# A change to a kernel

A Trainium2 kernel in raw Bass. Each change is traced through the code before it is run; then its result is given, and at the end why.

## The inputs

From the reference program:

~~~python
kernel_name = 'mk_conv_preact_d2_conv_nhwc384_r4_81de7d'
_drawn_inputs = setup_inputs
def setup_inputs(seed: int=0):
    np.random.seed(seed)
    _w = jnp.asarray
    def _rec_inputs():
        import jax
        import jax.numpy as jnp
        _gk = jax.random.key(seed)
        x = -0.0001476 + 0.9999 * jax.random.normal(jax.random.fold_in(_gk, 1), (32, 56, 56, 96), jnp.float32)
        return x
    x = _rec_inputs()
    def _L0_conv_setup():
        import jax, jax.numpy as jnp
        import numpy as np
        B, H, W, C = (32, 56, 56, 96)
        HEADS, K, PAD, STRIDE = (12, 3, 1, 2)
        KK = K * K
        key = jax.random.key(seed)
        ks = jax.random.split(key, 5)
        x = jax.random.normal(ks[0], (B, H, W, C), jnp.float32)
        W_v = jax.random.normal(ks[1], (C, C), jnp.float32) / np.float32(np.sqrt(C))
        W_a = jax.random.normal(ks[2], (C, KK * KK * HEADS), jnp.float32) / np.float32(np.sqrt(C))
        b_a = jnp.zeros((KK * KK * HEADS,), jnp.float32)
        W_o = jax.random.normal(ks[3], (C, C), jnp.float32) / np.float32(np.sqrt(C))
        b_o = jnp.zeros((C,), jnp.float32)
        return {'x': x, 'W_v': W_v, 'W_a': W_a, 'b_a': b_a, 'W_o': W_o, 'b_o': b_o}
    _L0_conv_all = _L0_conv_setup()
    _L0_conv_in = {k: v for k, v in _L0_conv_all.items() if k in ('W_v', 'W_a', 'b_a', 'W_o', 'b_o')}
    del _L0_conv_all
    def _L1_conv_setup():
        import jax, jax.numpy as jnp
        import numpy as np
        from jax import lax
        key = jax.random.key(seed)
        k1, k2 = jax.random.split(key)
        x = jax.random.normal(k1, (16, 28, 28, 96), dtype=jnp.float32)
        w = jax.random.normal(k2, (3, 3, 96, 1), dtype=jnp.float32)
        return {'x': x, 'w': w}
    _L1_conv_all = _L1_conv_setup()
    _L1_conv_in = {k: v for k, v in _L1_conv_all.items() if k in ('w',)}
    del _L1_conv_all
    return {'x': x, 'L0_conv_W_v': _L0_conv_in['W_v'], 'L0_conv_W_a': _L0_conv_in['W_a'], 'L0_conv_b_a': _L0_conv_in['b_a'], 'L0_conv_W_o': _L0_conv_in['W_o'], 'L0_conv_b_o': _L0_conv_in['b_o'], 'L1_conv_w': _L1_conv_in['w']}
def setup_inputs(seed=0):
    import zlib
    import numpy as np
    out = dict(_drawn_inputs(seed))
    spreads = {'L0_conv_b_a': (0.0, 0.58), 'L0_conv_b_o': (0.0, 0.1)}
    factors = {}
    for name, (base, spread) in spreads.items():
        noise = np.random.default_rng([zlib.crc32(name.encode()), seed]).standard_normal(out[name].shape)
        drawn = base * np.exp(spread * noise) if base else spread * noise
        out[name] = jnp.asarray(drawn.astype(out[name].dtype))
    for name, factor in factors.items():
        out[name] = (out[name] * factor).astype(out[name].dtype)
    return out
~~~

## The kernel

This version passes the check below.

~~~python
import concourse.bass as bass
from concourse import mybir
from contextlib import ExitStack
BATCH, SIDE, CH = 32, 56, 96
HEADS, DIM, TAPS = 12, 8, 3
GROUP = 3
WIN = SIDE // 2
GRID = WIN + 1
PIX = SIDE * SIDE
PAD_P = SIDE + 2
PAD_V = SIDE + 3
TP, TT = 112, PIX // 112
HALF = WIN // 2
UNIT = HALF * WIN
ROWS = (HALF + 1, HALF)
PIX0 = (0, SIDE // 2 - 1)
PIXN = (SIDE // 2 + 2, SIDE // 2 + 1)
V_ROWS = 2 * (HALF - 1) + 5
KK = TAPS * TAPS
QN = KK * HEADS
PN = TAPS * HEADS
CHUNK = 448
SCALE = float(DIM) ** -0.5
AXIS = {
    0: [(0, [(0, 1, 0)]), (1, [(0, 1, 1)]), (2, [(0, 1, 2)])],
    1: [(0, [(0, 2, 0)]), (1, [(0, 2, 1)]), (2, [(0, 2, 2), (1, 0, 0)]), (3, [(1, 0, 1)]), (4, [(1, 0, 2)])],
}
CLASSES = [(1, 1), (1, 0), (0, 1), (0, 0)]
TERMS = [(c, rv, cv, [(r, cols[0], TAPS if len(cols) == 2 else cols[0][1]) for r in rows])
         for c, (pr, pc) in enumerate(CLASSES) for rv, rows in AXIS[pr] for cv, cols in AXIS[pc]]
SLOTS = len(TERMS) // 2
LAST = [max(n for n, t in enumerate(TERMS) if t[0] == c) // 2 for c in range(4)]
BODY = 2 * SLOTS
LAG = 3
PRODUCTS = 4
V_CUTS = ((0, 8, 16, 23, 30), (0, 8, 15, 22, 29))
PARTS = 2
STACKED = PARTS * (TAPS + 1) * HEADS
SELS = TAPS + 1
PART_UP = 4096.0
V, LOG, IN, OUT, GA, GB = "values", "logits", "in", "out", "mean", "variance"
MAX, SUM, INV = "maximum", "sum", "inverse"
SUB, MUL, LOW = "less the maximum", "times the inverse", "second part"
EXP, UP, HIGH = "exponential", "scaled up", "first part"
AT = {
    "not pre": (0, 24, 28, 31, 34, 37, 41, 44, 47, 50, 53, 56),
    V: ((32, 33, 34, 35), (64, 64, 65, 66)),
    LOG: ((16, 17, 18, 19, 20, 21, 22, 23, 24), (42, 43, 45, 46, 48, 49, 51, 52, 54)),
    IN: (7, 8, 10, 10, 11, 11, 11),
    OUT: (57, 58, 59, 60, 61, 62, 63),
    GA: (12, 6),
    GB: (14, 10),
    "gn scale": (14, 10),
    "squares": (12, 6),
    "pooled": (12, 38),
    "pool normed": (14, 40),
    MAX: ((25, 26, 26, 27), (56, 57, 57, 58)),
    SUB: ((28, 29, 30, 31, 32, 33, 34, 35, 36), (59, 59, 60, 61, 62, 63, 64, 65, 66)),
    EXP: ((31, 34, 37), (62, 65, 67)),
    SUM: ((38, 39, 39, 40), (68, 69, 70, 71)),
    INV: ((41, 42), (72, 73)),
    UP: ((42,), (74,)),
    MUL: ((43, 43, 44, 45, 46, 47, 51, 52, 53), (75, 75, 76, 77, 78, 79, 83, 84, 85)),
    HIGH: ((46, 49, 53), (78, 81, 85)),
    LOW: ((48, 49, 50, 54, 55, 56, 57, 58, 59), (80, 81, 82, 86, 87, 88, 89, 90, 91)),
    "normed": (18, 36),
    "start x1": 4,
    "start acc": 3,
    "rimmed": 12,
    "taps": (*range(13, 25), *range(28, 38), *range(42, 56)),
}
PRE = [g for g in range(BODY)
       if TERMS[2 * (g % SLOTS)][0] == TERMS[2 * (g % SLOTS) + 1][0] and g not in AT["not pre"]]
assert len(AT["taps"]) == 4 * KK
def pieces(*kinds):
    return sorted([(at % BODY, at // BODY, kind, h, n) for kind in kinds for h in range(2)
                   for n, at in enumerate(AT[kind][h])], key=lambda p: p[0])
USES = sorted(pieces(V, LOG) + [(at, 0, kind, g, 0) for kind in (GA, GB) for g, at in enumerate(AT[kind])]
              + [(at, 0, kind, 0, n) for kind in (IN, OUT) for n, at in enumerate(AT[kind])], key=lambda p: p[0])
assert len(USES) % 2 == 0
SOFT = pieces(MAX, SUM, INV)
FINE = pieces(SUB, MUL, LOW)
SMOOTH = pieces(EXP, UP, HIGH)
def done(listed, home, *what):
    n = next(n for n, p in enumerate(listed) if p[2:] == what)
    return upto(len(listed), home + listed[n][1], n + 1)
def upto(per_body, i, n):
    return (i + 1) * per_body + n
def build_program(nc, x, W_v, W_a, b_a, W_o, b_o, w_conv, ident, group, select, out):
    F32, F16 = mybir.dt.float32, mybir.dt.float16
    ALU, ACT, AX = mybir.AluOpType, mybir.ActivationFunctionType, mybir.AxisListType
    ctx = ExitStack()
    with ctx:
        def sb(name, shape, dt=F32):
            return ctx.enter_context(nc.sbuf_tensor(name, shape, dt))
        def sem(name):
            return ctx.enter_context(nc.semaphore(name))
        idn = sb("idn", [TP, TP])
        grp = sb("grp", [CH, CH])
        sel = sb("sel", [STACKED, SELS, CH], F16)
        wv = sb("wv", [CH, CH])
        wo = sb("wo", [CH, CH])
        wa = sb("wa", [CH, KK, KK, HEADS])
        ba = sb("ba", [QN, KK])
        bo = sb("bo", [CH, 1])
        wc = sb("wc", [CH, KK])
        sg = sb("sg", [CH, KK])
        sg2 = sb("sg2", [CH, KK])
        half_neg = sb("half_neg", [CH, 1])
        eps = sb("eps", [CH, 1])
        quarter = sb("quarter", [CH, 1])
        tok_in = sb("tok_in", [TP, TT, CH])
        tok_out = sb("tok_out", [TP, 2, 4, CH])
        X0 = sb("X0", [CH, PIX])
        XN = sb("XN", [CH, PIXN[0], SIDE])
        X1 = sb("X1", [CH, SIDE, SIDE])
        ACC = sb("ACC", [CH, SIDE, SIDE])
        XP = sb("XP", [CH, PAD_P, PAD_P])
        VAL = [sb(f"VAL{h}", [CH, V_ROWS, PAD_V]) for h in range(2)]
        pc = sb("pc", [CH, PIXN[0], WIN])
        pooled = sb("pooled", [CH, ROWS[0], WIN])
        att = [sb(f"att{h}", [QN, KK, ROWS[h] * WIN]) for h in range(2)]
        top = [sb(f"top{h}", [QN, ROWS[h] * WIN]) for h in range(2)]
        parts = [sb(f"part{p}", [QN, KK, ROWS[0], GRID], F16) for p in range(PARTS)]
        stack = [sb(f"stack{h}", [STACKED, TAPS, KK, HALF + 1, GRID], F16) for h in range(2)]
        prod = sb("prod", [CH, PRODUCTS, 2, UNIT])
        sums = sb("sums", [CH, 2, 7])
        squares = sb("squares", [CH, 2, 2])
        spill = sb("spill", [CH, 7])
        nmean = sb("nmean", [CH, 2])
        gvar = sb("gvar", [CH, 2])
        gve = sb("gve", [CH, 2])
        rstd = sb("rstd", [CH, 2])
        rstd_4 = sb("rstd_4", [CH, 1])
        shift = sb("shift", [CH, 2])
        bc = [ctx.enter_context(nc.psum_tensor(f"bc{b}", [128, 2, 512], F32)) for b in range(2)]
        acc = [ctx.enter_context(nc.psum_tensor(f"acc{b}", [128, 512], F32)) for b in range(2)]
        side = [ctx.enter_context(nc.psum_tensor(f"side{b}", [128, 512], F32)) for b in range(2)]
        weights_in = sem("weights_in")
        weights_up = sem("weights_up")
        pads_zero = sem("pads_zero")
        bcast_full = sem("bcast_full")
        prod_ready = sem("prod_ready")
        summed = sem("summed")
        y_added = sem("y_added")
        side_full = sem("side_full")
        side_read = sem("side_read")
        xn_ready = sem("xn_ready")
        pool_step = sem("pool_step")
        pool_normed = sem("pool_normed")
        soft_step = sem("soft_step")
        fine_step = sem("fine_step")
        smooth_step = sem("smooth_step")
        pre_added = sem("pre_added")
        stacked = [sem(f"stacked{h}") for h in range(2)]
        gn_square = sem("gn_square")
        gn_scale = sem("gn_scale")
        acc_init = sem("acc_init")
        x1_init = sem("x1_init")
        xp_ready = sem("xp_ready")
        tapped = sem("tapped")
        x_in = sem("x_in")
        y_out = [sem(f"y_out{b}") for b in range(2)]
        N_W = 8 + KK
        N_PADS = 10
        RESTACK = 16 * 4 * PARTS * TAPS // 2
        x_v = x.rearrange("b h w c -> b (h w) c").rearrange("b (p t) c -> b p t c", t=TT)
        out_v = out.rearrange("b h w c -> b (h w) c").rearrange("b (p t) c -> b p t c", t=TT)
        X0t = X0[:, :].rearrange("c (p t) -> c t p", t=TT)
        ACCf = ACC[:, :, :].rearrange("c h w -> c (h w)")
        ACCt = ACCf.rearrange("c (p t) -> c t p", t=TT)
        X0i = X0[:, :].rearrange("c (h w) -> c h w", w=SIDE)
        wa_in = X1[:, :, :].rearrange("c h w -> c (h w)")[:, 0:KK * QN]
        def a4(h):
            return att[h][:, :, :].rearrange("r k (i j) -> r k i j", j=WIN)
        def use_on(use, s1, s2, cv):
            _, late, kind, which, _ = use
            if kind == OUT or (kind in (GA, GB) and which == 1):
                return cv
            return s2 if late else s1
        def chunks(kind, g):
            return 1 if g else (7 if kind == GA else 2)
        def store_no(i, k):
            return 16 * ((4 - k % 2) * (i - 1) + k // 2 + 1)
        def until(eng, sm, value):
            if not isinstance(value, int) or value > 0:
                eng.wait_ge(sm, value)
        def skip(eng, sm, n=1):
            eng.drain().then_inc(sm, n)
        def steps(eng, body):
            body(-1, True, False, False)
            body(0, True, True, False)
            with eng.Fori(1, BATCH - 1) as i:
                body(i, True, True, True)
            body(BATCH - 1, False, True, True)
            body(BATCH, False, False, True)
        block = ctx.enter_context(nc.Block())
        @block.sync
        def _(sp):
            for dst, src in ((idn[:, :], ident), (grp[:, :], group), (wv[:, :], W_v), (wo[:, :], W_o),
                             (bo[:, :], b_o.rearrange("(c o) -> c o", o=1)),
                             (wa_in, W_a)):
                sp.dma_start(dst, src).then_inc(weights_in, 16)
            sp.dma_start(tok_in[0:STACKED, 0:SELS, :], select).then_inc(weights_in, 16)
            ba_v = b_a.rearrange("(n q k) -> q n k", n=HEADS, q=KK)
            for q in range(KK):
                sp.dma_start(ba[q * HEADS:(q + 1) * HEADS, :], ba_v[q]).then_inc(weights_in, 16)
            sp.dma_start(wc[:, :], w_conv).then_inc(weights_in, 16)
            for b in range(2):
                sp.sem_inc(y_out[b], 16)
            sp.wait_ge(weights_up, 2)
            def restack(home, h):
                for p, (sm, pieces, last) in enumerate(((smooth_step, SMOOTH, (HIGH, h, 2)), (fine_step, FINE, (LOW, h, KK - 1)))):
                    until(sp, sm, done(pieces, home, *last))
                    for q in range(TAPS):
                        sp.dma_start(stack[h][p * PN:(p + 1) * PN, q, :, 0:ROWS[h], :],
                                     parts[p][q * PN:(q + 1) * PN, :, 0:ROWS[h], :]).then_inc(stacked[h], 16)
                        row = PARTS * PN + p * HEADS
                        n = ROWS[h] * GRID - 1
                        sp.dma_start(
                            stack[h][row:row + HEADS, q].rearrange("r (a b) i j -> r a b (i j)", b=TAPS)[:, :, 2, 0:n],
                            parts[p][q * PN:q * PN + HEADS].rearrange("r (a b) i j -> r a b (i j)", b=TAPS)[:, :, 0, 1:n + 1],
                        ).then_inc(stacked[h], 16)
            def body(i, s1, s2, cv):
                if s1:
                    until(sp, side_full, done(USES, i - 1, IN, 0, 6))
                    sp.dma_start(tok_in[:, :, :], x_v[i + 1]).then_inc(x_in, 16)
                if s2:
                    restack(i - 1, 1)
                if s1:
                    restack(i, 0)
            steps(sp, body)
            for b in range(2):
                sp.wait_ge(y_out[b], store_no(BATCH + 1, b))
        @block.gpsimd
        def _(pool):
            nc.gpsimd.memset(half_neg[:, :], -0.5).then_inc(pads_zero, 1)
            nc.gpsimd.memset(quarter[:, :], 0.25).then_inc(pads_zero, 1)
            nc.gpsimd.memset(eps[:, :], 1e-5).then_inc(pads_zero, 1)
            nc.gpsimd.memset(XP[:, :, :], 0.0).then_inc(pads_zero, 1)
            for h in range(2):
                nc.gpsimd.memset(VAL[h][:, :, :], 0.0).then_inc(pads_zero, 1)
                nc.gpsimd.memset(stack[h][:, :, :, :, :], 0.0).then_inc(pads_zero, 1)
            for p in range(PARTS):
                nc.gpsimd.memset(parts[p][:, :, :, :], 0.0).then_inc(pads_zero, 1)
            pool.wait_ge(pads_zero, N_PADS)
            def pooling(i, h):
                n = 0 if h == 0 else 2
                until(pool, side_read, done(USES, i, IN, 0, 6))
                until(pool, pool_step, upto(4, i, n))
                r0 = 2 * (HALF if h else 0)
                nr = 2 * min(ROWS[h], WIN)
                xv = X0i[:, r0:r0 + nr, :].rearrange("c r (w two) -> c r w two", two=2)
                nc.gpsimd.tensor_tensor(pc[:, 0:nr, :], xv[:, :, :, 0], xv[:, :, :, 1],
                                        ALU.add).then_inc(pool_step, 1)
                until(pool, pool_step, upto(4, i, n + 1))
                until(pool, side_full, done(USES, i if h else i - 1, LOG, 1 - h, KK - 1))
                pv = pc[:, 0:nr, :].rearrange("c (r two) w -> c r two w", two=2)
                nc.gpsimd.tensor_tensor(pooled[:, 0:ROWS[h], :], pv[:, :, 0, :], pv[:, :, 1, :],
                                        ALU.add).then_inc(pool_step, 1)
            def fine(home, what, h, k):
                if what == SUB:
                    if k == 0:
                        until(pool, soft_step, done(SOFT, home, MAX, h, 3))
                    nc.gpsimd.tensor_tensor(att[h][:, k, :], att[h][:, k, :], top[h][:, :],
                                            ALU.subtract).then_inc(fine_step, 1)
                elif what == MUL:
                    if k == 0:
                        until(pool, smooth_step, done(SMOOTH, home, UP, h, 0))
                    nc.gpsimd.tensor_tensor(att[h][:, k, :], att[h][:, k, :], top[h][:, :],
                                            ALU.mult).then_inc(fine_step, 1)
                else:
                    until(pool, smooth_step, done(SMOOTH, home, HIGH, h, k // 3))
                    nc.gpsimd.tensor_tensor(parts[1][:, k, 0:ROWS[h], 0:WIN], a4(h)[:, k], parts[0][:, k, 0:ROWS[h], 0:WIN],
                                            ALU.subtract).then_inc(fine_step, 1)
            def pre_add(i, g):
                until(pool, prod_ready, upto(BODY, i, g + 1))
                p = prod[:, g % PRODUCTS, :, :]
                nc.gpsimd.tensor_tensor(p[:, 0, :], p[:, 0, :], p[:, 1, :], ALU.add).then_inc(pre_added, 1)
            def norm_scale(i, g):
                n = 0 if g else 3
                c = slice(g, g + 1)
                until(pool, side_read, done(USES, i, GB, g, 0))
                nc.gpsimd.tensor_tensor(gve[:, c], eps[:, :], gvar[:, c], ALU.subtract).then_inc(gn_scale, 1)
                until(pool, gn_scale, upto(7, i, n + 1))
                nc.gpsimd.tensor_tensor(rstd[:, c], gve[:, c], half_neg[:, :], ALU.pow).then_inc(gn_scale, 1)
                until(pool, gn_scale, upto(7, i, n + 2))
                nc.gpsimd.tensor_tensor(shift[:, c], nmean[:, c], rstd[:, c], ALU.mult).then_inc(gn_scale, 1)
                if g == 0:
                    nc.gpsimd.tensor_tensor(rstd_4[:, :], rstd[:, c], quarter[:, :], ALU.mult).then_inc(gn_scale, 1)
            def body(i, s1, s2, cv):
                for g in range(BODY):
                    h, s = divmod(g, SLOTS)
                    for at, late, *what in FINE:
                        if at == g:
                            if s2 if late else s1:
                                fine(i - late, *what)
                            else:
                                skip(pool, fine_step)
                    for at, do, sm, n, which in ((AT["gn scale"][1], lambda: norm_scale(i, 1), gn_scale, 3, cv),
                                                 (AT["gn scale"][0], lambda: norm_scale(i, 0), gn_scale, 4, s1),
                                                 (AT["pooled"][0], lambda: pooling(i, 0), pool_step, 2, s1),
                                                 (AT["pooled"][1], lambda: pooling(i, 1), pool_step, 2, s1)):
                        if at == g:
                            if which:
                                do()
                            else:
                                skip(pool, sm, n)
                    if g in PRE:
                        if s2:
                            pre_add(i, g)
                        elif g == PRE[0]:
                            skip(pool, pre_added, len(PRE))
            steps(pool, body)
        @block.scalar
        def _(act):
            act.wait_ge(weights_in, 16 * N_W)
            act.wait_ge(pads_zero, N_PADS)
            def read_use(i, n, late, kind, which, k):
                bank = side[n % 2]
                until(act, side_full, upto(len(USES), i, n + 1))
                if kind == V:
                    h = which
                    r0, r1 = V_CUTS[h][k], V_CUTS[h][k + 1]
                    if k == 0:
                        until(act, prod_ready, upto(BODY, i, 0 if h else SLOTS))
                    top_row = 1 - h
                    ins = nc.scalar.activation(
                        VAL[h][:, top_row + r0:top_row + r1, 1:1 + SIDE],
                        bank[0:CH, 0:(r1 - r0) * SIDE].rearrange("c (r w) -> c r w", w=SIDE), ACT.Identity)
                elif kind == LOG:
                    h, cols = which, ROWS[which] * WIN
                    until(act, fine_step, done(FINE, i - 1, LOW, h, k))
                    ins = nc.scalar.activation(att[h][:, k, :], bank[0:QN, 0:cols],
                                               ACT.Identity, bias=ba[:, k:k + 1])
                elif kind == IN:
                    if k == 0:
                        until(act, x1_init, upto(1, i, 1))
                        until(act, pool_step, upto(4, i, 0))
                    ins = nc.scalar.activation(X0t[:, 4 * k:4 * k + 4, :],
                                               bank[0:CH, 0:4 * TP].rearrange("c (t p) -> c t p", t=4), ACT.Identity,
                                               accum_out=sums[:, 0, k:k + 1])
                elif kind == OUT:
                    act.wait_ge(y_out[k % 2], store_no(i, k))
                    ins = nc.scalar.activation(tok_out[:, k % 2, :, :],
                                               bank[0:TP, 0:4 * CH].rearrange("p (t c) -> p t c", t=4), ACT.Identity)
                else:
                    g = which
                    n_in = chunks(kind, g)
                    ins = nc.scalar.activation(spill[:, 0:n_in], bank[0:CH, 0:n_in], ACT.Identity,
                                               accum_out=(nmean if kind == GA else gvar)[:, g:g + 1])
                ins.then_inc(side_read, 1)
            def store(i, k):
                until(act, side_read, done(USES, i, OUT, 0, k))
                act.dma_start(out_v[i - 1, :, 4 * k:4 * k + 4, :], tok_out[:, k % 2, :, :]).then_inc(y_out[k % 2], 16)
            def smooth(home, what, h, n):
                if what == EXP:
                    a = att[h][:, 3 * n:3 * n + 3, :]
                    until(act, fine_step, done(FINE, home, SUB, h, 3 * n + 2))
                    ins = nc.scalar.activation(a, a, ACT.Exp, scale=SCALE)
                elif what == UP:
                    until(act, soft_step, done(SOFT, home, INV, h, 1))
                    ins = nc.scalar.activation(top[h][:, :], top[h][:, :], ACT.Identity, scale=PART_UP)
                else:
                    until(act, fine_step, done(FINE, home, MUL, h, 3 * n + 2))
                    if n == 0:
                        until(act, stacked[1 - h], RESTACK * (home + 1 + h))
                        until(act, bcast_full, upto(BODY, home, BODY if h else SLOTS))
                    ins = nc.scalar.activation(parts[0][:, 3 * n:3 * n + 3, 0:ROWS[h], 0:WIN], a4(h)[:, 3 * n:3 * n + 3],
                                               ACT.Identity)
                ins.then_inc(smooth_step, 1)
            def normed(i, h):
                if h == 0:
                    until(act, gn_scale, upto(7, i, 7))
                until(act, side_read, done(USES, i if h else i - 1, V, 1 - h, 3))
                rows = slice(PIX0[h], PIX0[h] + PIXN[h])
                nc.scalar.activation(XN[:, 0:PIXN[h], :], X0i[:, rows, :], ACT.Identity,
                                     bias=shift[:, 0:1], scale=rstd[:, 0:1]).then_inc(xn_ready, 1)
            def pool_norm(i, h):
                until(act, gn_scale, upto(7, i, 7))
                until(act, pool_step, upto(4, i, 2 * h + 2))
                p = pooled[:, 0:ROWS[h], :]
                nc.scalar.activation(p, p, ACT.Identity, bias=shift[:, 0:1],
                                     scale=rstd_4[:, :]).then_inc(pool_normed, 1)
            def start_acc(i):
                until(act, y_added, upto(8, i, 0))
                nc.scalar.activation(ACC[:, :, :], X1[:, :, :], ACT.Identity, accum_out=sums[:, 1, 0:1]).then_inc(acc_init, 1)
            def square_1(i):
                until(act, side_read, done(USES, i, GA, 1, 0))
                until(act, tapped, upto(36, i, 0))
                nc.scalar.activation(XP[:, 1:1 + SIDE, 1:1 + SIDE], ACC[:, :, :], ACT.Square, bias=nmean[:, 1:2],
                                     accum_out=squares[:, 1, 0:1]).then_inc(gn_square, 1)
            def square_0(i, n):
                if n == 0:
                    until(act, side_read, done(USES, i, GA, 0, 0))
                    until(act, side_read, done(USES, i - 1, V, 1, 3))
                else:
                    until(act, gn_square, upto(3, i, 2))
                rows = slice(n * WIN, (n + 1) * WIN)
                nc.scalar.activation(XN[:, 0:WIN, :], X0i[:, rows, :], ACT.Square, bias=nmean[:, 0:1],
                                     accum_out=squares[:, 0, n:n + 1]).then_inc(gn_square, 1)
            def start_x1(i):
                until(act, acc_init, upto(1, i, 1))
                until(act, side_read, done(USES, i - 1, IN, 0, 6))
                nc.scalar.activation(X1[:, :, :], X0i, ACT.Identity, bias=bo[:, 0:1]).then_inc(x1_init, 1)
            def rimmed(i):
                until(act, gn_scale, upto(7, i, 3))
                nc.scalar.activation(XP[:, 1:1 + SIDE, 1:1 + SIDE], ACC[:, :, :], ACT.Identity,
                                     bias=shift[:, 1:2], scale=rstd[:, 1:2]).then_inc(xp_ready, 1)
            def body(i, s1, s2, cv):
                more = [(at, smooth, (i - late, *what), smooth_step, s2 if late else s1) for at, late, *what in SMOOTH]
                more += [(AT["squares"][0], square_0, (i, n), gn_square, s1) for n in range(2)]
                more += [(AT["start acc"], start_acc, (i,), acc_init, cv), (AT["start x1"], start_x1, (i,), x1_init, s2),
                        (AT["squares"][1], square_1, (i,), gn_square, cv), (AT["rimmed"], rimmed, (i,), xp_ready, cv),
                        (AT["pool normed"][0], pool_norm, (i, 0), pool_normed, s1), (AT["pool normed"][1], pool_norm, (i, 1), pool_normed, s1)]
                more += [(AT["normed"][h], normed, (i, h), xn_ready, s1) for h in range(2)]
                for g in range(BODY):
                    for n, use in enumerate(USES):
                        if use[0] == g:
                            if use_on(use, s1, s2, cv):
                                read_use(i, n, *use[1:])
                            else:
                                skip(act, side_read)
                            if use[2] == OUT and cv:
                                store(i, use[4])
                    for at, do, what, sm, on in more:
                        if at == g:
                            if on:
                                do(*what)
                            else:
                                skip(act, sm)
            steps(act, body)
        @block.vector
        def _(dve):
            dve.wait_ge(weights_in, 16 * N_W)
            nc.vector.tensor_copy(wa[:, :, :, :], wa_in.rearrange("c (n q k) -> c k q n", n=HEADS, q=KK)).then_inc(
                weights_up, 1)
            nc.vector.tensor_copy(sel[:, :, :], tok_in[0:STACKED, 0:SELS, :]).then_inc(weights_up, 1)
            nc.vector.tensor_scalar(wc[:, :], wc[:, :], -1.0, 1.0, ALU.max, ALU.min).then_inc(weights_up, 1)
            dve.wait_ge(weights_up, 3)
            nc.vector.tensor_scalar(sg[:, :], wc[:, :], 0.0, None, ALU.is_gt).then_inc(weights_up, 1)
            nc.vector.tensor_scalar(sg2[:, :], wc[:, :], 0.0, None, ALU.is_lt).then_inc(weights_up, 1)
            dve.wait_ge(weights_up, 5)
            nc.vector.tensor_tensor(sg[:, :], sg[:, :], sg2[:, :], ALU.subtract).then_inc(weights_up, 1)
            dve.wait_ge(weights_up, 6)
            nc.vector.tensor_tensor(sg[:, :], sg[:, :], wc[:, :], ALU.subtract).then_inc(weights_up, 1)
            dve.wait_ge(weights_up, 7)
            nc.vector.tensor_tensor(sg[:, :], sg[:, :], wc[:, :], ALU.add).then_inc(weights_up, 1)
            dve.wait_ge(weights_up, 8)
            dve.wait_ge(pads_zero, N_PADS)
            def product(i, g):
                h, s = divmod(g, SLOTS)
                if s == 0:
                    until(dve, side_read, done(USES, i - 1, V, h, 3))
                (_, r0, c0, _), (_, r1, c1, _) = TERMS[2 * s:2 * s + 2]
                v0 = VAL[h][:, r0:r0 + 2 * HALF - 1:2, c0:c0 + 2 * WIN - 1:2]
                v = bass.AP(v0.tensor, v0.offset, [v0.ap[0], [(r1 - r0) * PAD_V + c1 - c0, 2], *v0.ap[1:]])
                until(dve, bcast_full, upto(BODY, i, g + 1))
                until(dve, summed, upto(BODY, i, g + 1 - PRODUCTS))
                b = bc[g % 2][0:CH, :, 0:UNIT].rearrange("c a (i j) -> c a i j", j=WIN)
                nc.vector.tensor_tensor(prod[:, g % PRODUCTS, :, :].rearrange("c a (i j) -> c a i j", j=WIN),
                                        b, v, ALU.mult).then_inc(prod_ready, 1)
            def add_class(i, h, c):
                until(dve, summed, upto(BODY, i, h * SLOTS + LAST[c] + 1))
                if h == 0 and c == 0:
                    until(dve, x1_init, upto(1, i, 1))
                pr, pq = CLASSES[c]
                r0 = 2 * HALF * h + pr
                xv = X1[:, r0:r0 + 2 * HALF - 1:2, pq:pq + 2 * WIN - 1:2]
                nc.vector.tensor_tensor(xv, acc[c % 2][0:CH, 0:UNIT].rearrange("c (i j) -> c i j", j=WIN), xv,
                                        ALU.add).then_inc(y_added, 1)
            def soft(home, what, h, n):
                w = ROWS[h] * WIN
                c = slice(n * w // 4, (n + 1) * w // 4)
                by_window = att[h][:, :, :].rearrange("r k n -> r n k")
                if what == MAX:
                    if n == 0:
                        until(dve, side_read, done(USES, home, LOG, h, KK - 1))
                        until(dve, fine_step, done(FINE, home - 1, MUL, h, KK - 1))
                    ins = nc.vector.tensor_reduce(top[h][:, c], by_window[:, c, :], AX.X, ALU.max)
                elif what == SUM:
                    if n == 0:
                        until(dve, smooth_step, done(SMOOTH, home, EXP, h, 2))
                    ins = nc.vector.tensor_reduce(top[h][:, c], by_window[:, c, :], AX.X, ALU.add)
                else:
                    c = slice(n * w // 2, (n + 1) * w // 2)
                    until(dve, soft_step, done(SOFT, home, SUM, h, 2 * n + 1))
                    ins = nc.vector.reciprocal(top[h][:, c], top[h][:, c])
                ins.then_inc(soft_step, 1)
            def tap(i, n):
                t, part = divmod(n, 4)
                ty, tx = divmod(t, TAPS)
                r0 = part * (SIDE // 4)
                if n == 0:
                    until(dve, xp_ready, upto(1, i, 1))
                until(dve, tapped, upto(36, i, n - 3))
                a = ACC[:, r0:r0 + SIDE // 4, :]
                nc.vector.scalar_tensor_tensor(a, XP[:, r0 + ty:r0 + ty + SIDE // 4, tx:tx + SIDE], sg[:, t:t + 1], a,
                                               ALU.mult, ALU.add).then_inc(tapped, 1)
            add_at = {min(LAST[c] + LAG + 1, SLOTS - 1): c for c in range(3)}
            def body(i, s1, s2, cv):
                plan = [(at, soft, (i - late, *what), soft_step, s2 if late else s1) for at, late, *what in SOFT]
                plan += [(at, tap, (i, n), tapped, cv) for n, at in enumerate(AT["taps"])]
                for g in range(BODY):
                    h, s = divmod(g, SLOTS)
                    if s2:
                        product(i, g)
                    elif s == 0 and s1:
                        skip(dve, prod_ready, SLOTS)
                        skip(dve, y_added, 4)
                    if s2 and s in add_at:
                        add_class(i, h, add_at[s])
                    if s == 2 and (s2 if h else cv):
                        add_class(i if h else i - 1, 1 - h, 3)
                    for at, do, what, sm, on in plan:
                        if at == g:
                            if on:
                                do(*what)
                            else:
                                skip(dve, sm)
            steps(dve, body)
        @block.tensor
        def _(pe):
            pe.wait_ge(weights_in, 16 * N_W)
            pe.wait_ge(weights_up, 2)
            pe.wait_ge(pads_zero, N_PADS)
            def fill_use(i, n, late, kind, which, k):
                bank = side[n % 2]
                until(pe, side_read, upto(len(USES), i, n - 1))
                if kind == V:
                    h = which
                    r0, r1 = V_CUTS[h][k], V_CUTS[h][k + 1]
                    if k == 0:
                        until(pe, xn_ready, upto(2, i - late, h + 1))
                    last = nc.tensor.matmul(bank[0:CH, 0:(r1 - r0) * SIDE], wv[:, :], XN[:, r0:r1, :],
                                            start=True, stop=True)
                elif kind == LOG:
                    h = which
                    if k == 0:
                        until(pe, pool_normed, upto(2, i, h + 1))
                    last = nc.tensor.matmul(bank[0:QN, 0:ROWS[h] * WIN], wa[:, k, :, :],
                                            pooled[:, 0:ROWS[h], :], start=True, stop=True)
                elif kind == IN:
                    if k == 0:
                        until(pe, x_in, 16 * (i + 2))
                    for t in range(4):
                        last = nc.tensor.transpose(bank[0:CH, t * TP:(t + 1) * TP], tok_in[:, 4 * k + t, :], idn[:, :])
                elif kind == OUT:
                    if k == 0:
                        until(pe, tapped, upto(36, i, 36))
                    for t in range(4):
                        last = nc.tensor.transpose(bank[0:TP, t * CH:(t + 1) * CH], ACCt[:, 4 * k + t, :],
                                                   idn[0:CH, 0:CH])
                else:
                    g = which
                    if kind == GB:
                        until(pe, gn_square, upto(3, i, 1 if g else 3))
                    elif g:
                        until(pe, acc_init, upto(1, i, 1))
                    else:
                        until(pe, side_read, done(USES, i, IN, 0, 6))
                    src = (sums if kind == GA else squares)[:, g, 0:chunks(kind, g)]
                    last = nc.tensor.matmul(bank[0:CH, 0:chunks(kind, g)], grp[:, :], src, start=True, stop=True)
                last.then_inc(side_full, 1)
            def broadcast(i, g):
                h, s = divmod(g, SLOTS)
                if s == 0:
                    until(pe, stacked[h], RESTACK * (i + 1))
                until(pe, prod_ready, upto(BODY, i, g - 1))
                for a in range(2):
                    _, _, _, who = TERMS[2 * s + a]
                    for n, ((si, qi, ki), (sj, qj, kj), which) in enumerate(who):
                        last = nc.tensor.matmul(
                            bc[g % 2][0:CH, a, 0:UNIT], sel[:, which, :],
                            stack[h][:, qi, ki * TAPS + kj, si:si + HALF, sj:sj + WIN],
                            start=(n == 0), stop=(n == len(who) - 1))
                last.then_inc(bcast_full, 1)
            def add_up(i, g):
                h, s = divmod(g, SLOTS)
                if g in PRE:
                    until(pe, pre_added, upto(len(PRE), i, PRE.index(g) + 1))
                else:
                    until(pe, prod_ready, upto(BODY, i, g + 1))
                for a in range(1 if g in PRE else 2):
                    t = 2 * s + a
                    c = TERMS[t][0]
                    first = t == 0 or TERMS[t - 1][0] != c
                    if first:
                        until(pe, y_added, upto(8, i, 4 * h + c - 1))
                    last = nc.tensor.matmul(acc[c % 2][0:CH, 0:UNIT], wo[:, :], prod[:, g % PRODUCTS, a, :],
                                            start=first, stop=s == LAST[c] and (g in PRE or t == 2 * s + 1 or TERMS[t + 1][0] != c))
                last.then_inc(summed, 1)
            def body(i, s1, s2, cv):
                for g in range(BODY):
                    h, s = divmod(g, SLOTS)
                    if s2:
                        broadcast(i, g)
                        if g >= LAG:
                            add_up(i, g - LAG)
                    elif s1 and s == 0:
                        skip(pe, bcast_full, SLOTS)
                        skip(pe, summed, SLOTS)
                    if g < LAG and cv:
                        add_up(i - 1, BODY + g - LAG)
                    for n, use in enumerate(USES):
                        if use[0] == g:
                            if use_on(use, s1, s2, cv):
                                fill_use(i, n, *use[1:])
                            else:
                                skip(pe, side_full)
            steps(pe, body)
_INS = ["x", "L0_conv_W_v", "L0_conv_W_a", "L0_conv_b_a", "L0_conv_W_o", "L0_conv_b_o", "L1_conv_w"]
def kernel(**inputs):
    import numpy as np
    from concourse import bacc
    from concourse.bass_utils import run_bass_kernel_spmd
    ident = np.eye(TP, dtype=np.float32)
    chan = np.arange(CH)
    group = np.where(chan[:, None] // GROUP == chan[None, :] // GROUP, np.float32(-1.0 / (GROUP * PIX)), np.float32(0.0))
    row = np.arange(STACKED)
    shifted = row >= PARTS * PN
    head = row % HEADS == chan[:, None] // DIM
    column = np.where(shifted, TAPS, row // HEADS % TAPS)
    fed = [column == q for q in range(TAPS)] + [(column == TAPS - 1) | shifted]
    select = np.ascontiguousarray((np.stack(fed)[:, None, :] & head[None]).transpose(2, 0, 1)) * np.float32(1 / PART_UP)
    nc = bacc.Bacc("TRN2", target_bir_lowering=False, num_devices=1)
    arrays, args = {}, []
    for name in _INS:
        arrays["in_" + name] = np.ascontiguousarray(inputs[name])
    arrays["in_L1_conv_w"] = np.ascontiguousarray(np.asarray(inputs["L1_conv_w"]).reshape(KK, CH).T)
    arrays["ident"], arrays["group"], arrays["select"] = ident, group, select
    for name, a in arrays.items():
        args.append(nc.dram_tensor(name, a.shape, mybir.dt.from_np(a.dtype), kind="ExternalInput").ap())
    args.append(nc.dram_tensor("out", (BATCH, SIDE, SIDE, CH), mybir.dt.float32, kind="ExternalOutput").ap())
    build_program(nc, *args)
    r = run_bass_kernel_spmd(nc, [arrays], core_ids=[0])
    return r.results[0]["out"]
~~~

## The check

Each version is built for the chip and then run in the instruction-level simulator with its race detector on. The run must end, and the outputs must be finite and agree with the reference within bounds. A version can fail by a data race, a semaphore race, a deadlock, NaN or inf, wrong values, a read of memory that it has not written, or a refusal by the build. The simulator fills memory that was never written with NaN and refuses most reads of bytes that still belong to an earlier tile.

## Change 1, to the kernel above

~~~diff
--- before.py
+++ after.py
@@ -66,12 +66,14 @@
     "normed": (18, 36),
     "start x1": 4,
     "start acc": 3,
-    "rimmed": 12,
-    "taps": (*range(13, 25), *range(28, 38), *range(42, 56)),
+    "rimmed": 11,
+    "centred": (12, 12, 13, 13),
+    "taps": (*range(15, 25), *range(29, 38), *range(43, 56)),
 }
 PRE = [g for g in range(BODY)
        if TERMS[2 * (g % SLOTS)][0] == TERMS[2 * (g % SLOTS) + 1][0] and g not in AT["not pre"]]
-assert len(AT["taps"]) == 4 * KK
+TAP_N = 4 * (KK - 1)
+assert len(AT["taps"]) == TAP_N
 def pieces(*kinds):
     return sorted([(at % BODY, at // BODY, kind, h, n) for kind in kinds for h in range(2)
                    for n, at in enumerate(AT[kind][h])], key=lambda p: p[0])
@@ -109,6 +111,8 @@
         half_neg = sb("half_neg", [CH, 1])
         eps = sb("eps", [CH, 1])
         quarter = sb("quarter", [CH, 1])
+        one = sb("one", [CH, 1])
+        centre = sb("centre", [CH, 3])
         tok_in = sb("tok_in", [TP, TT, CH])
         tok_out = sb("tok_out", [TP, 2, 4, CH])
         X0 = sb("X0", [CH, PIX])
@@ -158,11 +162,12 @@
         acc_init = sem("acc_init")
         x1_init = sem("x1_init")
         xp_ready = sem("xp_ready")
+        centred = sem("centred")
         tapped = sem("tapped")
         x_in = sem("x_in")
         y_out = [sem(f"y_out{b}") for b in range(2)]
         N_W = 8 + KK
-        N_PADS = 10
+        N_PADS = 11
         RESTACK = 16 * 4 * PARTS * TAPS // 2
         x_v = x.rearrange("b h w c -> b (h w) c").rearrange("b (p t) c -> b p t c", t=TT)
         out_v = out.rearrange("b h w c -> b (h w) c").rearrange("b (p t) c -> b p t c", t=TT)
@@ -236,6 +241,7 @@
         def _(pool):
             nc.gpsimd.memset(half_neg[:, :], -0.5).then_inc(pads_zero, 1)
             nc.gpsimd.memset(quarter[:, :], 0.25).then_inc(pads_zero, 1)
+            nc.gpsimd.memset(one[:, :], 1.0).then_inc(pads_zero, 1)
             nc.gpsimd.memset(eps[:, :], 1e-5).then_inc(pads_zero, 1)
             nc.gpsimd.memset(XP[:, :, :], 0.0).then_inc(pads_zero, 1)
             for h in range(2):
@@ -244,6 +250,7 @@
             for p in range(PARTS):
                 nc.gpsimd.memset(parts[p][:, :, :, :], 0.0).then_inc(pads_zero, 1)
             pool.wait_ge(pads_zero, N_PADS)
+            pool.wait_ge(weights_up, 8)
             def pooling(i, h):
                 n = 0 if h == 0 else 2
                 until(pool, side_read, done(USES, i, IN, 0, 6))
@@ -278,15 +285,21 @@
                 p = prod[:, g % PRODUCTS, :, :]
                 nc.gpsimd.tensor_tensor(p[:, 0, :], p[:, 0, :], p[:, 1, :], ALU.add).then_inc(pre_added, 1)
             def norm_scale(i, g):
-                n = 0 if g else 3
+                n = 0 if g else 6
                 c = slice(g, g + 1)
                 until(pool, side_read, done(USES, i, GB, g, 0))
                 nc.gpsimd.tensor_tensor(gve[:, c], eps[:, :], gvar[:, c], ALU.subtract).then_inc(gn_scale, 1)
-                until(pool, gn_scale, upto(7, i, n + 1))
+                until(pool, gn_scale, upto(10, i, n + 1))
                 nc.gpsimd.tensor_tensor(rstd[:, c], gve[:, c], half_neg[:, :], ALU.pow).then_inc(gn_scale, 1)
-                until(pool, gn_scale, upto(7, i, n + 2))
+                until(pool, gn_scale, upto(10, i, n + 2))
                 nc.gpsimd.tensor_tensor(shift[:, c], nmean[:, c], rstd[:, c], ALU.mult).then_inc(gn_scale, 1)
-                if g == 0:
+                if g:
+                    s = sg[:, KK // 2:KK // 2 + 1]
+                    nc.gpsimd.tensor_tensor(centre[:, 0:1], s, rstd[:, c], ALU.mult).then_inc(gn_scale, 1)
+                    until(pool, gn_scale, upto(10, i, n + 4))
+                    nc.gpsimd.tensor_tensor(centre[:, 1:2], centre[:, 0:1], one[:, :], ALU.add).then_inc(gn_scale, 1)
+                    nc.gpsimd.tensor_tensor(centre[:, 2:3], s, shift[:, c], ALU.mult).then_inc(gn_scale, 1)
+                else:
                     nc.gpsimd.tensor_tensor(rstd_4[:, :], rstd[:, c], quarter[:, :], ALU.mult).then_inc(gn_scale, 1)
             def body(i, s1, s2, cv):
                 for g in range(BODY):
@@ -297,7 +310,7 @@
                                 fine(i - late, *what)
                             else:
                                 skip(pool, fine_step)
-                    for at, do, sm, n, which in ((AT["gn scale"][1], lambda: norm_scale(i, 1), gn_scale, 3, cv),
+                    for at, do, sm, n, which in ((AT["gn scale"][1], lambda: norm_scale(i, 1), gn_scale, 6, cv),
                                                  (AT["gn scale"][0], lambda: norm_scale(i, 0), gn_scale, 4, s1),
                                                  (AT["pooled"][0], lambda: pooling(i, 0), pool_step, 2, s1),
                                                  (AT["pooled"][1], lambda: pooling(i, 1), pool_step, 2, s1)):
@@ -371,13 +384,13 @@
                 ins.then_inc(smooth_step, 1)
             def normed(i, h):
                 if h == 0:
-                    until(act, gn_scale, upto(7, i, 7))
+                    until(act, gn_scale, upto(10, i, 10))
                 until(act, side_read, done(USES, i if h else i - 1, V, 1 - h, 3))
                 rows = slice(PIX0[h], PIX0[h] + PIXN[h])
                 nc.scalar.activation(XN[:, 0:PIXN[h], :], X0i[:, rows, :], ACT.Identity,
                                      bias=shift[:, 0:1], scale=rstd[:, 0:1]).then_inc(xn_ready, 1)
             def pool_norm(i, h):
-                until(act, gn_scale, upto(7, i, 7))
+                until(act, gn_scale, upto(10, i, 10))
                 until(act, pool_step, upto(4, i, 2 * h + 2))
                 p = pooled[:, 0:ROWS[h], :]
                 nc.scalar.activation(p, p, ACT.Identity, bias=shift[:, 0:1],
@@ -387,7 +400,7 @@
                 nc.scalar.activation(ACC[:, :, :], X1[:, :, :], ACT.Identity, accum_out=sums[:, 1, 0:1]).then_inc(acc_init, 1)
             def square_1(i):
                 until(act, side_read, done(USES, i, GA, 1, 0))
-                until(act, tapped, upto(36, i, 0))
+                until(act, tapped, upto(TAP_N, i, 0))
                 nc.scalar.activation(XP[:, 1:1 + SIDE, 1:1 + SIDE], ACC[:, :, :], ACT.Square, bias=nmean[:, 1:2],
                                      accum_out=squares[:, 1, 0:1]).then_inc(gn_square, 1)
             def square_0(i, n):
@@ -404,14 +417,20 @@
                 until(act, side_read, done(USES, i - 1, IN, 0, 6))
                 nc.scalar.activation(X1[:, :, :], X0i, ACT.Identity, bias=bo[:, 0:1]).then_inc(x1_init, 1)
             def rimmed(i):
-                until(act, gn_scale, upto(7, i, 3))
+                until(act, gn_scale, upto(10, i, 3))
                 nc.scalar.activation(XP[:, 1:1 + SIDE, 1:1 + SIDE], ACC[:, :, :], ACT.Identity,
                                      bias=shift[:, 1:2], scale=rstd[:, 1:2]).then_inc(xp_ready, 1)
+            def centre_tap(i, part):
+                until(act, gn_scale, upto(10, i, 6))
+                until(act, xp_ready, upto(1, i, 1))
+                a = ACC[:, part * (SIDE // 4):(part + 1) * (SIDE // 4), :]
+                nc.scalar.activation(a, a, ACT.Identity, bias=centre[:, 2:3], scale=centre[:, 1:2]).then_inc(centred, 1)
             def body(i, s1, s2, cv):
                 more = [(at, smooth, (i - late, *what), smooth_step, s2 if late else s1) for at, late, *what in SMOOTH]
                 more += [(AT["squares"][0], square_0, (i, n), gn_square, s1) for n in range(2)]
                 more += [(AT["start acc"], start_acc, (i,), acc_init, cv), (AT["start x1"], start_x1, (i,), x1_init, s2),
-                        (AT["squares"][1], square_1, (i,), gn_square, cv), (AT["rimmed"], rimmed, (i,), xp_ready, cv),
+                        (AT["squares"][1], square_1, (i,), gn_square, cv), *((at, centre_tap, (i, n), centred, cv) for n, at in enumerate(AT["centred"])),
+                         (AT["rimmed"], rimmed, (i,), xp_ready, cv),
                         (AT["pool normed"][0], pool_norm, (i, 0), pool_normed, s1), (AT["pool normed"][1], pool_norm, (i, 1), pool_normed, s1)]
                 more += [(AT["normed"][h], normed, (i, h), xn_ready, s1) for h in range(2)]
                 for g in range(BODY):
@@ -489,11 +508,15 @@
                 ins.then_inc(soft_step, 1)
             def tap(i, n):
                 t, part = divmod(n, 4)
+                t += t >= KK // 2
                 ty, tx = divmod(t, TAPS)
                 r0 = part * (SIDE // 4)
                 if n == 0:
                     until(dve, xp_ready, upto(1, i, 1))
-                until(dve, tapped, upto(36, i, n - 3))
+                if n < 4:
+                    until(dve, centred, upto(4, i, n + 1))
+                else:
+                    until(dve, tapped, upto(TAP_N, i, n - 3))
                 a = ACC[:, r0:r0 + SIDE // 4, :]
                 nc.vector.scalar_tensor_tensor(a, XP[:, r0 + ty:r0 + ty + SIDE // 4, tx:tx + SIDE], sg[:, t:t + 1], a,
                                                ALU.mult, ALU.add).then_inc(tapped, 1)
@@ -547,7 +570,7 @@
                         last = nc.tensor.transpose(bank[0:CH, t * TP:(t + 1) * TP], tok_in[:, 4 * k + t, :], idn[:, :])
                 elif kind == OUT:
                     if k == 0:
-                        until(pe, tapped, upto(36, i, 36))
+                        until(pe, tapped, upto(TAP_N, i, 36))
                     for t in range(4):
                         last = nc.tensor.transpose(bank[0:TP, t * CH:(t + 1) * CH], ACCt[:, 4 * k + t, :],
                                                    idn[0:CH, 0:CH])
~~~

### Trace

1. The diff, hunk by hunk.
   - `AT`: "rimmed" moves 12 to 11, "centred" (12, 12, 13, 13) is new, and "taps" shrinks. `TAP_N = 4 * (KK - 1)`.
   - Tiles `one` [96,1] and `centre` [96,3]; semaphore `centred`; `N_PADS` 10 to 11.
   - Pool: a memset of `one`, and a wait `weights_up` 8.
   - `norm_scale`: base `n` for g=0 becomes 6, three new ops for g=1, stride 7 to 10, skip count 3 to 6.
   - ACT: waits with stride 10, `square_1` with stride `TAP_N`, new `centre_tap` on `ACC`, and its plan entries.
   - DVE `tap`: skips t=4. Taps 0..3 wait on `centred`, later ones on `tapped` with stride `TAP_N`.
   - PE: the wait before OUT becomes `until(pe, tapped, upto(TAP_N, i, 36))`.

2. Tables. `range(15, 25)` has 10 entries, `range(29, 38)` 9 and `range(43, 56)` 13, so 32 in total. TAP_N = 4*8 = 32, and the assertion holds. The last tap sits at g=55 and OUT starts at g=57.

3. Setup. The memsets are half_neg, quarter, one, eps, XP, two VAL, two stack and two parts: 11, equal to `N_PADS`. Is `sg` final before Pool reads it? The last write of `sg` increments `weights_up` to 8, and Pool waits for 8. The DVE reaches it through `weights_in` alone, before its own pads wait, so there is no cycle here.

4. Space per partition. The large tiles: constants and wa about 6416; tok_in 10752; tok_out 3072; X0, X1 and ACC 37632; XN 6720; XP 13456; VAL 14632; pc and pooled 5040; att 29232; top 3248; parts 15660; stack 46980; prod 12544; small ones about 144. The sum is 205528 bytes against about 212992 usable. The new 16 bytes, even padded, fit.

5. `gn_scale` counts. With g=1: gve 1, rstd 2, shift 3, centre0 4, then centre1 5 and centre2 6. With g=0 (base 6): 7, 8, 9, 10. The stride is 10. Skips give 6 + 4 = 10. The wait `n + 4` = 4 comes before centre1 reads centre0, and it also covers `shift`, since only four increments of that body have been issued by then. All these operands are [96,1] SBUF tiles, which Pool can read. `rimmed` waits 3 with centre0 possibly behind shift; centre0 works on the same partitions per core, and each core takes Pool instructions in order, so shift is complete by the third increment. Closed.

6. `centre_tap`. `ACC` is written in place after `rimmed` read it; `xp_ready` upto(1,i,1) covers that. Scale `centre[:,1:2]` and bias `centre[:,2:3]` are ready at count 6. Value: ACC*(1 + s*rstd) + s*shift equals ACC + s*(rstd*ACC + shift), which is the centre tap. `one` and `centre` are written before they are read.

7. Taps. t = n//4, plus 1 from t=4 on, so t runs 0..3 and 5..8. Tap n<4 writes part n after `centred` n+1. Tap 4 waits `tapped` 1, on the same part. Skips of `centred` give 4 per body, so upto(4,i,n+1) is consistent. `tapped` rises 32 per body, by skips when cv is false. `square_1` waits (i+1)*32, which is every tap of earlier bodies; its write of XP is then ordered after their reads.

8. The PE wait. Is 36 still the right offset with a stride of 32? Body -1 issues 32 skips: 32. Body 0 issues 32 skips: 64. Body 1 is the first with cv true: its taps carry the count from 64 to 96. At g=57 of body 1, PE in `fill_use` OUT k=0 waits upto(32, 1, 36) = 2*32 + 36 = 100. The count available from body 1 is 96, so four taps of body 2 are needed.

9. Can the DVE run ahead and supply them? Tap 0 of body 2 waits `xp_ready` upto(1,2,1) = 4. That count comes from bodies -1, 0 and 1 (3 in all) plus `rimmed` of body 2 on ACT. ACT, in body 1 at g=57, is in `read_use` for OUT k=0, waiting `side_full` for the very use that PE has not filled. ACT's program cannot get to body 2. `xp_ready` stays at 3, `tapped` stays at no more than 96, and PE waits for 100. The cycle is PE on DVE, DVE on ACT, ACT on PE.

10. Is there another source of `tapped`? Only `tap` and its skip in the DVE plan increment it, and the skip applies only when cv is false, which is not so in body 2. A middle body i has (i+2)*32 available against (i+2)*32 + 4 wanted, the same shortage. The last body, 32, would have no later body at all. The loop does not rescue it: the stall is in body 1, the first trip of `Fori`.

11. Does anything fail sooner? The bodies before use skips for cv work, and steps 3 to 7 find the new accesses ordered. In body 1, `centre_tap` and the taps run with matching counts up to g=55. No earlier wrong value or uninitialised read shows, and no output store is issued.

12. Forecast: the offset 36 left under stride 32 makes PE wait for four taps of the next image, which themselves need ACT to pass PE's unfilled bank. This holds on every schedule and stops the kernel in body 1, before any output is written. Deadlock is expected.

Verdict before the run: it deadlocks (chance of passing: 2 in 100).

### Result

The version deadlocked.

~~~text
DeadlockException: Deadlock detected!
simulate(): machine quiescent with 14 timeline(s) still parked — deadlock:
  Core 0: DVE waits for PE, PE waits for DVE.
  The program has branches, so an instruction said to be still to come may never run.
  Core 0: DVE is stuck at I-2987 (EventSemaphore, just before kernel.py:480): bcast_full (Sem103) is 186 and must be >= 187. PE I-3994 (Matmult, kernel.py:596) adds 1 on each pass of its loop, and PE is stuck in that loop at I-4745; 127 more instructions would add to it.
  Core 0: PE is stuck at I-4745 (Matmult, kernel.py:575): tapped (Sem124) is 96 and must be >= 100. DVE I-2591 (TensorScalarPtr, kernel.py:521) adds 1 on each pass of its loop, and DVE is stuck in that loop at I-2987; 95 more instructions would add to it.
  Core 0: ACT is stuck at I-5408 (FusedRegOps, just before kernel.py:358): side_full (Sem107) is 125 and must be >= 126. PE I-4011 (Matmult, kernel.py:558) adds 1 on each pass of its loop, and PE is stuck in that loo
~~~

## Trying a fix

Steps 8 to 10 found it: PE, I-4745, wants `tapped` 100 and has 96. ACT's `side_full` 125 against 126 fits it; DVE stops sooner than step 9 says, on `bcast_full` 186 against 187. The message is cut. The offset must be `TAP_N`; no other printed wait keeps 36.

~~~diff
--- before.py
+++ after.py
@@ -571,5 +571,5 @@
                 elif kind == OUT:
                     if k == 0:
-                        until(pe, tapped, upto(TAP_N, i, 36))
+                        until(pe, tapped, upto(TAP_N, i, TAP_N))
                     for t in range(4):
                         last = nc.tensor.transpose(bank[0:TP, t * CH:(t + 1) * CH], ACCt[:, 4 * k + t, :],
~~~

In body 1 PE now waits for 2*32 + 32 = 96, which the taps up to g=55 supply, and every later body follows the same count. It still covers the last write of each part of `ACC`. No space or increment changes. The remaining risk is a fault in the new `centre_tap` path or the `gn_scale` waits that the stall hid; their counts and orders agree on rereading, so a pass is likely. Chance of passing: 94 in 100.

The patched version passed the check.

The run confirms that the patch cures the stall: the check ended with outputs within bounds, and the centre tap stays in ACT. The wait now asks for exactly the 32 taps of a body, which is no more order than the output transposes need, and no overlap or part of the change is given up. No other place needs mending. The patched version was not run on a chip.

## Why change 1 failed

The deciding rule is that a wait must be met by increments that can occur while the waiting engine stands at it; that they cannot here comes from the code's counts. Before the change the stride and the offset of this wait were both 36, the length of `AT["taps"]`, so it asked for exactly the taps up to its own body. Every engine's stream carries the same counts on a chip, so the code implies a hang there too (not run).

The trace in hindsight. The forecast was right, and step 8 decided it. Step 9 is false in "The cycle is PE on DVE, DVE on ACT, ACT on PE": DVE never reaches body 2's tap or its `xp_ready` wait of 4. It stops in body 1 at the `product` of g = 58, whose broadcast PE would issue only after its stuck wait, so the cycle is only DVE and PE. Step 12's "which themselves need ACT to pass PE's unfilled bank" is a true dependency of body 2's taps, but DVE stops before it matters. ACT's own stop at the first OUT read, named in step 9, is real. The patched version keeps the new centre tap and its counts, so the check raised nothing against steps 3 to 7.

To carry over. When a change alters how many increments a semaphore gets per loop body, recompute both the stride and the offset of every wait on it. An offset above the new stride asks for next-body increments, so check whether the producer can reach them while the waiter is stopped.
